# A change to a kernel

A Trainium2 kernel in raw Bass. Each change is traced through the code before it is run; then its result is given, and at the end why.

## The inputs

The reference program's inputs, by name, type and shape:

~~~text
x: float32 [4, 256, 256]
ctx_2048: float32 [4, 1601, 256]
mask_BxSx4224_bf0: bool [4, 256, 528]
L0_attn_w_qkv: float32 [768, 256]
L0_attn_w_out: float32 [256, 256]
L0_xattn_wq: float32 [256, 256]
L0_xattn_wk: float32 [256, 256]
L0_xattn_wv: float32 [256, 256]
L0_xattn_wo: float32 [256, 256]
L0_ffn_w_gate: float32 [1024, 256]
L0_ffn_w_up: float32 [1024, 256]
L0_ffn_w_down: float32 [256, 1024]
L1_attn_Wq: float32 [256, 2048]
L1_attn_Wkvc: float32 [256, 64]
L1_attn_Wkdec: float32 [64, 512]
L1_attn_Wvdec: float32 [64, 512]
L1_attn_Wqrope: float32 [256, 1024]
L1_attn_Wkrope: float32 [64, 256]
L1_attn_Wo: float32 [3072, 256]
L1_xattn_Wq: float32 [256, 256]
L1_xattn_Wg: float32 [256, 256]
L1_xattn_bg: float32 [256]
L1_xattn_Wkv: float32 [512, 256]
L1_xattn_Wo: float32 [256, 256]
L1_ffn_w_gate: float32 [256, 8]
L1_ffn_w1: float32 [8, 256, 512]
L1_ffn_w3: float32 [8, 256, 512]
L1_ffn_w2: float32 [8, 512, 256]
~~~

## The kernel

This version passes the check below. Parts that the changes do not touch are left out, as marked.

~~~python
import numpy as np
import concourse.bass as bass
from concourse import mybir
from contextlib import ExitStack
F32 = mybir.dt.float32
F32R = mybir.dt.float32r
BF16 = mybir.dt.bfloat16
U32 = mybir.dt.uint32
I32 = mybir.dt.int32
ACT = mybir.ActivationFunctionType
ALU = mybir.AluOpType
AX = mybir.AxisListType.X
P = 128
B, S, E = 4, 256, 256
# ... lines 15 to 22 left out
H0F = H0 // KT
# ... lines 24 to 34 left out
FF = 1024
# ... lines 36 to 90 left out
def build(nc, d, xs, ys, out):
    with ExitStack() as ctx:
        def sb(name, shape, dt=F32):
            return ctx.enter_context(nc.sbuf_tensor(name, shape, dt))
# ... lines 95 to 117 left out
        PS_S = ctx.enter_context(nc.psum_tensor("banks03", [P, 4, 512], F32))
        PS_T = ctx.enter_context(nc.psum_tensor("banks45", [P, 2, 512], F32))
        PS = [PS_S[:, n, :] for n in range(4)] + [PS_T[:, n, :] for n in range(2)]
# ... lines 121 to 127 left out
        ident16 = sb("ident16", [P, P], BF16)
        cbias = sb("cbias", [P, 3 * P], BF16)
        ones = sb("ones", [P, P])
# ... lines 131 to 147 left out
        w_ff = sb("w_ff", [P, 3, 2 * FF], BF16)
        k_lean = w_ff[0:RD, 2, :].bitcast(F32).rearrange("p (h c) -> p h c", h=H1)
# ... lines 150 to 185 left out
        sm = U3.cut(4, H0F, P)
        PT = U3.cut(2, H0F, P)
        vpad = U3.cut(2, 3, H0 * D0P)
        w_o0 = U3.cut(KT, E)
        oT = U3.cut(KT, S)
        U3.start(0)
        pair = lambda *shape: [U3.cut(*shape), U3.cut(*shape)]
        xq = pair(KT, S)
        xk = pair(KT, S)
        xv = pair(TPB, E)
        prob = U3.cut(KEYS + 1)[:, 0:KEYS]
        probT = pair(CB + TPB, P)
        ek_at = U3.at
        kf_lo = U3.cut(3, 2 * E)
        kf_at = U3.at
        kf_hi = U3.cut(2, 2 * E)
        xo = U3.cut(E)
        xoT = U3.cut(KT, P)
        fr = U3.cut(E)
        fq = U3.cut(NT, E, dt=BF16)
        U3.start(ek_at)
        m1 = U3.cut(KT, E + 2)
        U3.start(kf_at)
        m1T = U3.cut(KT, E)
        U3.start(2560)
        fqT = U3.cut(2, KT, S, dt=BF16)
        sg = U3.cut(2, 512)
        hh = U3.cut(2, FF)
        hr = U3.cut(FF)
        hq = U3.cut(2, FF, dt=BF16)
        hqT = U3.cut(2, FF // P, P, dt=BF16)
        U3.start(0)
        cT = U3.cut(2, S)
        dx = [U3.cut(2, KT, S), U3.cut(2, KT, S)]
        qe = U3.cut(3, S)
        cR = U3.cut(2, TPB, LAT)
        U3.start(4096)
        dp = U3.cut(6, 3, P)
        dpT = U3.cut(4, 3 * P)
        DO_RING = PAIRS + 2
        doT = pair(DO_RING, S)
        w_all = arena[:, 0:NE * EXP_W].rearrange("p (e w) -> p e w", e=NE)
        late = Region(NE * EXP_W, N2 + N1 + N3 - NE * EXP_W)
        eq = w_qkv[:, :, 0:2 * E]
        qf = w_ff[:, 0, :].bitcast(F32).rearrange("p (s k t) -> p s k t", s=2, k=KT)
        gate = w_x0
        before16, ones16 = w_ff[:, 1, 0:P], w_ff[:, 1, P:2 * P]
        eat = late.cut(2, KT, S)
        eav = late.cut(2, TPB, E)
        router_at = 9984 - (NE * EXP_W - N2 - N1) + B * KT * S
        late.start(0)
        xg = late.cut(2, E + 2)
        xgT = [late.cut(2, KT, P), late.cut(2, KT, P)]
        sa = late.cut(FI)
        hs = late.cut(FI)
        hT = late.cut(FM, P)
        yt = late.cut(2, E)
        mw = [w_x1[:, 0:4, :, :].rearrange("p a k e -> p (a k e)").rearrange("p (n f) -> p n f", n=2), late.cut(2, KT * FI)]
        assert late.at <= router_at
        late.start(router_at)
        rt = late.cut(NT, NE)
        rt2 = late.cut(NT, NE)
        wgt = late.cut(NT, NE)
        slots = late.cut(NT, NE)
        rtop = late.cut(NT)
        rsm = late.cut(NT)
        rsi = late.cut(NT)
        shi = late.cut(NT)
        ssm = late.cut(NT)
        w_lo, w_hi = late.cut(NT), late.cut(NT)
        rcmp = late.cut(TPB, NE, NE)
        rcm2 = late.cut(TPB, NE, NE)
        kept16 = late.cut(NT, NE, dt=BF16)
        rank = late.cut(NT, NE)
        ebase = late.cut(B, NE)
        tok_rows = late.cut(2, NT, dt=U32)
        y_ids = late.cut(Y_IDS, dt=U32)
        chosen = late.cut(NT, NE)
        etiles = late.cut(NE)
        eends = late.cut(NE)
        eskip = late.cut(NE)
        tcmp = late.cut(TILES, NE)
        tab = late.cut(2, TILES)
        table = late.cut(2, TILES, dt=I32)
        y_lo = arena[:, 0:NT * E].rearrange("p (t e) -> p t e", t=NT)
        y_hi = arena[:, NT * E:2 * NT * E].rearrange("p (t e) -> p t e", t=NT)
        mx = sb("mx", [P, 4, H0F])
        rsum = sb("rsum", [P, 4, H0F])
        rinv = sb("rinv", [P, 4, H0F])
        bmx = sb("bmx", [P, 8])
        bsum = sb("bsum", [P, 8])
        fs = sb("fs", [P, NT, 8])
        fh = sb("fh", [P, 3, 8])
        dmx = sb("dmx", [P, 8, 2])
        dsm = sb("dsm", [P, 8, 2])
        dri = sb("dri", [P, 8, 2])
        eri = sb("eri", [P, TPB, KT * HT])
        names = """ld_x ld_q0 ld_k0 ld_v0 ld_rows ld_x01 ld_ctxT ld_ctxR ld_ffn_lat ld_cbias ld_wqo ld_out
            const_set ln_var ln_rstd ln_done xT_raw xT_done
            a_q a_k a_v a_q_sb a_k_sb a_v_sb a_vmix a_s a_add a_max a_exp a_rinv a_norm
            a_pt a_pt_act a_pt_dve a_o a_o_sb a_y a_y_sb ld_rest
            b_q b_k b_v hi_part lo_part c_Thi c_Tlo c_Rhi c_Rlo wk_split b_s b_max b_exp b_t b_pt_hi b_pt b_o b_o_sb b_ot b_ot_sb b_y
            x_k x_neg x_exp x_kf x_kf_hi x_kf_lo x_m1 x_m1_sb x_m1T x_m1T_sb x_kv x_kvbd
            w_abs w_sum w_scale w_round w_tern
            f_sc f_fac f_round f_q f_qT f_qT_sb f_gu f_sig f_h f_hsc f_hround f_hq f_hqT f_hqT_sb f_y
            d_w d_w_sb d_c d_c_sb d_rot d_q d_q_sb d_s d_max d_exp d_rinv d_norm
            d_t d_t_act d_t_dve d_o d_o_sb d_o_lo d_y
            e_g e_sig e_q e_exp e_qf e_nd e_av e_avT e_at e_y
            ld_zero_exp r_set r_log r_act r_exp r_v r_kept r_count r_rows m_ids r_scat r_table
            m_x0 m_x1 m_xT m_xT_sb m_xT_lo m_w_hi m_w_lo m_g m_u m_silu m_h m_hT m_hT_sb m_y m_y_sb m_st0 m_st1
            y_got01 y_got23 y_got45 y_got67
            dve_step pool_step""".split()
        G = {n: sem(n) for n in names}
        y_got = ("y_got01", "y_got23", "y_got45", "y_got67")
        d_parts = ["x0", "w0", "w1"]
        for p in range(B * PAIRS):
            if p % PAIRS == PAIRS - 2 and p // PAIRS + 1 < B:
                d_parts.append(f"x{p // PAIRS + 1}")
            if p + 2 < PAIRS:
                d_parts.append(f"w{p + 2}")
            if 0 <= p - 3 < PAIRS:
                d_parts.append(f"o{p - 3}")
        def split_of(part):
            return 3 * B + d_parts.index(part) + 1
        def score_bank(h):
            return PS[1 + h % 3]
        def r32(a):
            if a.dtype == F32R:
                return a
            at = a.offset
            if a.tensor.name == w_x1.name:
                t, rows = w_x1_split, 5 * KT * E
            else:
                t, rows = U2_split, N2
                if at >= N2:
                    t, rows, at = U1_split, N1, at - N2
                if at >= N1 and t is U1_split:
                    t, rows, at = U3_split, N3, at - N1
            assert at < rows
            return bass.AP(t, at, [[rows, a.ap[0][1]]] + list(a.ap[1:]))
        xs_words = xs.rearrange("r w -> (r w)").unsqueeze(1)
        block = ctx.enter_context(nc.Block())
        def PS_xT(stage, b):
            return PS[7] if stage == 1 and b > 1 else (PS[6], PS[0], PS[7], PS[6])[stage]
        NG = B * GROUPS
        def on_act(n):
            return n % GROUPS in (1, 2)
        def pt_done(n):
            count = sum(on_act(i) == on_act(n) for i in range(n + 1))
            return G["a_pt_act" if on_act(n) else "a_pt_dve"], count
        @block.sync
        def _(sp):
            def load(dst, src, s):
                sp.dma_start(dst, src).then_inc(G[s], 16)
            load(xT[:, :, 0:S], d["xT"][:, :, 0:S], "ld_x")
            for n, part in enumerate(("ld_q0", "ld_k0", "ld_v0")):
                load(w_qkv[:, :, n * E:(n + 1) * E], d["w_qkv"][:, :, n * E:(n + 1) * E], part)
                if n == 1:
                    load(cst[:, 0:C_BLK], d["cst"][:, 0:C_BLK], "ld_k0")
            load(xT[:, :, S:B * S], d["xT"][:, :, S:B * S], "ld_rest")
            load(w_o0, d["w_o0"], "ld_rest")
            load(x_row[:, :, :], d["x"].rearrange("(t p) e -> p t e", p=P), "ld_rows")
            load(cst[:, C_BLK:C_N], d["cst"][:, C_BLK:C_N], "ld_rows")
            for n in range(4):
                load(w_x0[:, n, :, :], d[f"w_x0_{n}"], "ld_x01")
            def load_ctxT(b):
                load(ctxT[LO], d["ctxT"][b], "ld_ctxT")
            def load_ctxR(b):
                src = d["ctx"][b]
                load(ctxR[LO][:, 0:CB - 1, 0:E], src[0:(CB - 1) * P, :].rearrange("(t p) e -> p t e", p=P), "ld_ctxR")
                load(ctxR[LO][0:CLAST, CB - 1, 0:E], src[(CB - 1) * P:CTX, :], "ld_ctxR")
            load_ctxT(0)
            load_ctxR(0)
            for n in range(5):
                load(w_x1[:, n, :, :], d[f"w_x1_{n}"], "ld_x01")
            load(bg[:, :], d["bg"], "ld_x01")
            for n in range(3):
                load(w_f32[:, n, :], d[f"w_f{n}"], "ld_ffn_lat")
            sp.wait_ge(G["const_set"], 6)
# ... lines 365 to 420 left out
        def _(pool):
            g = nc.gpsimd
            g.memset(ones[:, :], 1.0).then_inc(G["const_set"], 1)
            g.memset(vpad, 0.0).then_inc(G["const_set"], 1)
            g.memset(magic[:, :], MAGIC).then_inc(G["const_set"], 1)
            g.memset(mhalf[:, :], -0.5).then_inc(G["const_set"], 1)
            pool.wait_ge(G["const_set"], 2)
            g.tensor_scalar(r32(ctxR[LO][:, :, E:E + 2]), ones[:, 0:2 * CB].rearrange("p (t c) -> p t c", t=CB), 0.0, None, ALU.mult).then_inc(G["const_set"], 1)
            g.memset(zeros, 0.0).then_inc(G["const_set"], 1)
            pool.wait_ge(G["ld_k0"], 32)
            g.tensor_copy(ident16[:, :], ident).then_inc(G["const_set"], 1)
# ... lines 432 to 451 left out
            for n in range(NG):
# ... lines 453 to 462 left out
                g.tensor_tensor(sm[:, n % 4, :, :], sm[:, n % 4, :, :],
                                rinv[:, n % 4, :].unsqueeze(2).broadcast_to([P, H0F, P]), ALU.mult).then_inc(G["a_norm"], 1)
            pool.wait_ge(G["ld_zero_exp"], 16 * (NE + 1))
            g.tensor_scalar(r32(ctxR[HI][:, :, E:E + 2]), ones[:, 0:2 * CB].rearrange("p (t c) -> p t c", t=CB), 1.0, None, ALU.mult).then_inc(G["const_set"], 1)
            pool.wait_ge(G["ld_rows"], 32)
            for c in range(TOPK):
                g.tensor_copy(x_ids[:, :, E + c], cst[:, C_TOK + c * NT:C_TOK + (c + 1) * NT]).then_inc(G["const_set"], 1)
# ... lines 470 to 494 left out
            g.tensor_scalar(bg[:, :], bg[:, :], 0.5, None, ALU.mult).then_inc(G["const_set"], 1)
# ... lines 496 to 511 left out
            def r_scatter(b):
                pool.wait_ge(G["r_rows"], 2 * b + 2)
                pool.wait_ge(G["ln_done"], 4 * NT + 2 * b + 2)
                if b == 0:
                    pool.wait_ge(G["const_set"], 10)
# ... lines 517 to 554 left out
        def _(act):
# ... lines 556 to 573 left out
            def a_values(b):
                act.wait_ge(G["a_v"], b + 1)
                if b == 0:
                    act.wait_ge(G["const_set"], 2)
# ... lines 578 to 593 left out
            for n in range(NG):
                b, i = divmod(n, GROUPS)
                act.wait_ge(G["a_max"], n + 1)
                for h in range(H0F):
                    a.activation(sm[:, n % 4, h, :], sm[:, n % 4, h, :], ACT.Exp, bias=mx[:, n % 4, h:h + 1],
                                 accum_out=rsum[:, n % 4, h:h + 1]).then_inc(G["a_exp"], 1)
# ... lines 600 to 790 left out
            def e_gate(b):
                act.wait_ge(G["e_g"], b + 1)
                if b == 0:
                    act.wait_ge(G["const_set"], 11)
# ... lines 795 to 812 left out
            def d_exp(h):
                act.wait_ge(G["d_max"], 2 * h + 2)
                for j, (at, z) in enumerate(((0, 1), (1, 3))):
                    a.activation(dp[:, h % 6, at:z, :], score_bank(h)[:, at * P:z * P].rearrange("p (c k) -> p c k", k=P), ACT.Exp,
                                 bias=dmx[:, h % 8, j:j + 1], accum_out=dsm[:, h % 8, j:j + 1]).then_inc(G["d_exp"], 1)
# ... lines 818 to 923 left out
        def _(dve):
# ... lines 925 to 956 left out
                v.tensor_reduce(mx[:, n % 4, :], sm[:, n % 4, :, :], AX, ALU.max, negate=True).then_inc(G["a_max"], 1)
            def a_rinv(n):
                dve.wait_ge(G["a_exp"], H0F * (n + 1))
                v.reciprocal(rinv[:, n % 4, :], rsum[:, n % 4, :]).then_inc(G["a_rinv"], 1)
# ... lines 961 to 1046 left out
            dve.wait_ge(G["const_set"], 4)
# ... lines 1048 to 1065 left out
            def w_quant(n):
# ... lines 1067 to 1070 left out
                v.tensor_scalar(w_ff[:, n, :], w_f32[:, n, :], -1.0, None, ALU.max).then_inc(G["w_tern"], 1)
# ... lines 1072 to 1202 left out
            def d_rinv(p):
                for h in (2 * p, 2 * p + 1):
                    dve.wait_ge(G["d_exp"], 2 * h + 2)
                    v.reciprocal(dri[:, h % 8, :], dsm[:, h % 8, :]).then_inc(G["d_rinv"], 1)
# ... lines 1207 to 1327 left out
            v.tensor_scalar(ones16, ones[:, :], float(ROW_W), None, ALU.mult).then_inc(G["r_set"], 1)
# ... lines 1329 to 1433 left out
        def _(pe):
            def mm(o, w, x, start=True, stop=True, **k):
                return nc.tensor.matmul(o, w, x, start=start, stop=stop, **k)
            def project(o, w, x):
                for k in range(KT):
                    ins = mm(o, w(k), x(k), start=k == 0, stop=k == KT - 1)
                return ins
            def to_xT(stage, b):
                pe.wait_ge(G["ln_done"], (0, 2, 3, 4)[stage] * NT + 2 * b + 2)
                for k in range(KT):
                    for t in range(TPB):
                        ins = mm(PS_xT(stage, b)[:, k * S + t * P:k * S + (t + 1) * P], x_row[:, 2 * b + t, k * P:(k + 1) * P],
# ... lines 1446 to 1475 left out
            def a_scores(n):
# ... lines 1477 to 1483 left out
                for r in range(QUADS):
                    at = slice(r * D0P, (r + 1) * D0P)
                    for c in range(1 + t):
# ... lines 1487 to 1489 left out
                        ins = mm(PS[r][c * wide:(c + 1) * wide, 0:2 * P], q, kx_window(at, b, f, first, second),
# ... lines 1491 to 1497 left out
            def a_transpose(n):
# ... lines 1499 to 1501 left out
                for h in range(H0F):
                    ins = mm(PS[4 + h // 4][:, h % 4 * P:(h % 4 + 1) * P], sm[:, n % 4, h, :], ident, is_transpose=True)
                ins.then_inc(G["a_pt"], 1)
            def a_output(n):
# ... lines 1506 to 1516 left out
                for w, lo, hi in ((0, 0, P),) if t == 0 else ((2, P, P + WIN), (1, P + WIN, S)):
                    for j in range(2):
                        for r in range(QUADS):
                            h = 2 * r + j
                            at = (H0F * f + h) * D0P
                            ins = mm(PS[7][r * D0P:(r + 1) * D0P, f * S + lo:f * S + hi], vpad[:, b % 2, w, at:at + D0P],
# ... lines 1523 to 1530 left out
            def split(o, w, x, start=True, stop=True):
                mm(o, r32(w[HI]), r32(x[HI]), start=start, stop=False)
                mm(o, r32(w[HI]), r32(x[LO]), start=False, stop=False)
                return mm(o, r32(w[LO]), r32(x[HI]), start=False, stop=stop)
# ... lines 1535 to 1575 left out
            def b_transpose(u, c):
# ... lines 1577 to 1582 left out
                for j in range(4 if c < 3 else 3):
                    n = 4 * c + j
                    lo, hi = key_block(n)
                    ins = mm(PS[4 + c % 2][0:hi - lo, j * P:(j + 1) * P], prob[:, lo:hi], ident, is_transpose=True)
# ... lines 1587 to 1604 left out
            def b_outT(u):
# ... lines 1606 to 1608 left out
                for k in range(KT):
                    ins = mm(PS[7 if u % 2 else 6][:, k * P:(k + 1) * P], xo[:, k * P:(k + 1) * P], ident, is_transpose=True)
# ... lines 1611 to 1614 left out
                ins.then_inc(G["b_y"], 1)
            def x_keys(b):
                wk = lambda k: [w_x1[:, 0, k, :], wk_hi[:, k, :]]
                def key_fill(c):
                    if c < 2:
                        if b > 0:
                            pe.wait_ge(G["b_pt"], 8 * b)
                        else:
                            pe.wait_ge(*pt_done(NG - 1))
                    elif c < 4:
                        pe.wait_ge(G["b_exp"], 8 * b + c - 1)
                    else:
                        pe.wait_ge(G["x_kf"], CP * b + c - 3)
                    for t in range(2 * c, min(2 * c + 2, CB)):
                        rows = P if t < CB - 1 else CLAST
                        for k in range(KT):
                            ins = split(PS[KBANKS[c % 4]][0:rows, t % 2 * E:(t % 2 + 1) * E],
                                        [ctxT[i][:, k, t * P:t * P + rows] for i in (LO, HI)], wk(k), start=k == 0, stop=k == KT - 1)
                    ins.then_inc(G["x_k"], 1)
                if b == 0:
                    pe.wait_ge(G["wk_split"], 2)
                for c in range(4):
                    key_fill(c)
                if b == 0:
                    pe.wait_ge(G["xT_done"], B - 1)
                    to_xT(0, B - 1)
                    pe.wait_ge(G["xT_done"], B)
                    pe.wait_ge(G["const_set"], 8)
                else:
                    pe.wait_ge(G["w_scale"], b)
                pe.wait_ge(G["ln_var"], NT + 2 * b)
                for c in range(CP):
                    n = CP * b + c
                    for i, (at, z) in enumerate(RBLOCKS):
                        if 2 * c == at:
                            pe.wait_ge(G["c_Rlo"], NR * b + i + 1)
                    if c == CP - 1:
                        pe.wait_ge(G["c_Rlo"], NR * (b + 1))
                    pe.wait_ge(G["x_kf_lo"], n + 1)
                    for t in range(2 * c, min(2 * c + 2, CB)):
                        rows = P if t < CB - 1 else CLAST
                        for h in range(KT):
                            at = t % 2 * E + h * P
                            ins = split(PS[6 + h][:, 0:E + 2], [kf_lo[0:rows, n % 3, at:at + P], kf_hi[0:rows, n % 2, at:at + P]],
                                        [ctxR[i][0:rows, t, :] for i in (LO, HI)], start=t == 0, stop=t == CB - 1)
                    ins.then_inc(G["x_m1"], 1)
                    if c + 4 < CP:
                        key_fill(c + 4)
            def x_transpose(b):
                pe.wait_ge(G["x_m1_sb"], 2 * b + 2)
                for k in range(KT):
                    for h in range(KT):
                        ins = mm(PS[6][:, k * S + h * P:k * S + (h + 1) * P], m1[:, h, k * P:(k + 1) * P], ident, is_transpose=True)
                ins.then_inc(G["x_m1T"], 1)
            def x_values(b):
                pe.wait_ge(G["x_m1T_sb"], b + 1)
                for h in range(KT):
                    ins = project(PS[6][:, h * P:(h + 1) * P], lambda k: m1T[:, k, h * P:(h + 1) * P],
                                  lambda k: w_x1[:, 1, k, h * P:(h + 1) * P])
                ins.then_inc(G["x_kv"], 1)
            def f_transpose(b):
                pe.wait_ge(G["f_q"], 2 * b + 2)
                if b == 0:
                    pe.wait_ge(G["b_exp"], 8 * NT // 2)
                else:
                    pe.wait_ge(G["f_qT_sb"], b)
                o = PS[0][:, 0:S].bitcast(BF16)
                for k in range(KT):
                    for t in range(TPB):
                        ins = mm(o[:, k * S + t * P:k * S + (t + 1) * P], fq[:, TPB * b + t, k * P:(k + 1) * P], ident16[:, :], is_transpose=True)
                ins.then_inc(G["f_qT"], 1)
            def f_gate_up(t):
                b, j = divmod(t, TPB)
                pe.wait_ge(G["f_qT_sb"], b + 1)
                for c in range(2):
                    for n in range(2):
                        if t > 0:
                            pe.wait_ge(*((G["f_sig"], 2 * t + c - 1) if n == 0 else (G["f_h"], 2 * t + c - 1)))
                        if t == 0 and (n, c) == (1, 1):
                            pe.wait_ge(G["b_pt"], 4 * NT)
                        ins = project(PS[1 + 2 * c + n][:, :], lambda k: fqT[:, b % 2, k, j * P:(j + 1) * P],
                                      lambda k: w_ff[:, n, k * FF + c * 512:k * FF + (c + 1) * 512])
                        ins.then_inc(G["f_gu"], 1)
            pe.wait_ge(G["ld_x"], 16)
            pe.wait_ge(G["ld_q0"], 16)
            a_query(0)
            a_key(0)
            for n in range(NG + 2):
                b, i = divmod(n, GROUPS)
                if n == 0:
                    a_value(0)
                    pe.wait_ge(G["ld_k0"], 32)
                if n < NG:
                    a_scores(n)
                if i == 0 and 0 < b < B:
                    a_value(b)
                if i == 1 and b + 1 < B:
                    if b == 0:
                        pe.wait_ge(G["ld_rest"], 32)
                    a_query(b + 1)
                if i == 2 and b + 1 < B:
                    a_key(b + 1)
                if i == 3 and b > 0:
                    a_project_out(b - 1)
                if i == 3 and b >= 2:
                    if b + 1 < B:
                        pe.wait_ge(G["a_k_sb"], 2 * (b + 2))
                    else:
                        pe.wait_ge(G["a_v_sb"], b + 1)
                    to_xT(0, b - 2)
                if i == 0 and n > 0:
                    a_output(n - 4)
                if n >= 3 and (n - 3) % GROUPS > 0:
                    a_output(n - 3)
                if n >= 2:
                    a_transpose(n - 2)
                if n == NG:
                    b_project_q(0)
                    b_project_k(0)
            b_project_v(0)
            for b in range(B):
                for c in range(4):
                    b_score(2 * b, c)
                if b == 0:
                    a_output(NG - 1)
                    pe.wait_ge(G["xT_done"], B - 2)
                    to_xT(0, B - 2)
                    a_project_out(B - 1)
                if b > 0:
                    b_project_out(2 * b - 1)
                    pe.wait_ge(G["w_abs"], b)
                    pe.wait_ge(G["ln_var"], NT + 2 * b - 1)
                    mm(PS[6][:, 0:1], ones[:, :], wabs[:, b - 1:b]).then_inc(G["w_sum"], 1)
                x_keys(b)
                for c in range(4):
                    b_transpose(2 * b, c)
                    b_score(2 * b + 1, c)
                x_transpose(b)
                b_values(2 * b)
                x_values(b)
                for c in range(4):
                    b_transpose(2 * b + 1, c)
                    if c == 1 and b + 1 < B:
                        b_project_q(b + 1)
                if b + 1 < B:
                    b_project_k(b + 1)
                b_outT(2 * b)
                b_values(2 * b + 1)
                if b + 1 < B:
                    b_project_v(b + 1)
                b_project_out(2 * b)
                if b + 1 < B:
                    b_outT(2 * b + 1)
            f_transpose(0)
            b_outT(2 * B - 1)
            f_gate_up(0)
            b_project_out(2 * B - 1)
            def f_hiddenT(t):
                pe.wait_ge(G["f_hq"], t + 1)
                if t == 0:
                    pe.wait_ge(G["b_pt"], 4 * NT)
                else:
                    pe.wait_ge(G["f_hqT_sb"], t)
                o = PS[5][:, :].bitcast(BF16)
                for k in range(FF // P):
                    ins = mm(o[:, k * P:(k + 1) * P], hq[:, t % 2, k * P:(k + 1) * P], ident16[:, :], is_transpose=True)
                ins.then_inc(G["f_hqT"], 1)
            def f_down(t):
                pe.wait_ge(G["f_hqT_sb"], t + 1)
                pe.wait_ge(G["ln_var"], 2 * NT - 1 if t == 0 else 2 * NT + t)
                for k in range(FF // P):
                    ins = mm(PS[6][:, 0:E], hqT[:, t % 2, k, :], w_ff[:, 2, k * E:(k + 1) * E], start=k == 0, stop=k == FF // P - 1)
                ins.then_inc(G["f_y"], 1)
            def d_fold(t):
# ... lines 1789 to 1797 left out
                for i in range(2):
                    mm(half(i, 0), w_kd[:, g, :], w_qT[:, 2 * t + i, :], stop=False)
                for i in range(2):
                    mm(half(i, 0), k_turn[:, 2 * t + i, :], w_qrT[:, 2 * t + i, :], start=False)
                for i in range(2):
                    ins = mm(half(i, E), w_vd[:, g, :], w_oh[:, 2 * t + i, :])
                ins.then_inc(G["d_w"], 1)
            def d_turn_back(t):
                pe.wait_ge(G["d_w_sb"], 3 * t + 2)
                for k in range(KT):
                    ins = mm(PS[7][:, k * P:(k + 1) * P], w_mapT[:, k * P:(k + 1) * P], ident, is_transpose=True)
# ... lines 1809 to 1860 left out
            def d_mask(p):
                for h in (2 * p, 2 * p + 1):
# ... lines 1863 to 1867 left out
                    mm(diagonal, ident16[:, :], cbias[:, 0:P].unsqueeze(1).broadcast_to([P, TPB, P]), stop=False)
            def d_scores(p):
# ... lines 1870 to 1872 left out
                for t in reversed(range(TPB)):
                    for i in range(2):
                        at = slice(i * LAT, (i + 1) * LAT)
                        ins = mm(score_bank(2 * p + i)[:, t * P:(2 * t + 1) * P], qe[at, p % 3, t * P:(t + 1) * P],
# ... lines 1877 to 1880 left out
            def d_transpose(h):
# ... lines 1882 to 1886 left out
                for c in range(3):
                    ins = mm(PS[4 + h % 2][:, c * P:(c + 1) * P], dp[:, h % 6, c, :], ident, is_transpose=True)
                ins.then_inc(G["d_t"], 1)
            def d_values(p):
# ... lines 1891 to 1898 left out
                for t in range(TPB):
                    for h in (2 * p, 2 * p + 1):
                        o = PS[6][(h % 2) * LAT:(h % 2 + 1) * LAT, :]
                        ins = mm(o[:, t * P:S], cR[:, b % 2, t, :], dpT[:, h % 4, t * S:(2 + t) * P], start=t == 0, stop=t == 1)
                ins.then_inc(G["d_o"], 1)
            def d_out(t):
                b = t // TPB
                pe.wait_ge(G["d_o_lo"], PAIRS * (b + 1))
                pe.wait_ge(G["lo_part"], split_of(f"o{PAIRS - 1}"))
                if t % TPB == 0 and b > 0:
                    pe.wait_ge(G["xT_done"], 2 * B + b)
                if t % TPB == 1 and t < NT - 1:
                    pe.wait_ge(G["ln_var"], 3 * NT + t)
                y = PS[6][:, 0:E] if t == NT - 1 else PS[7][:, t % TPB * E:(t % TPB + 1) * E]
                for i in range(PAIRS):
                    ins = split(y,
                                [o[:, (PAIRS * b + i) % DO_RING, t % TPB * P:(t % TPB + 1) * P] for o in doT],
                                [w[:, i, :] for w in (w_vo, w_vh)], start=i == 0, stop=i == PAIRS - 1)
                ins.then_inc(G["d_y"], 1)
            def e_feature_rows(bank, b, n, s):
                pe.wait_ge(G["xT_done"], 2 * B + b + 1)
                for f in range(KT):
                    ins = project(PS[bank][:, f * S:(f + 1) * S], lambda k: w_x1[:, n, k, f * P:(f + 1) * P],
                                  lambda k: xT[:, k, b * S:(b + 1) * S])
                ins.then_inc(G[s], 1)
            def e_gate(b):
                if b == 0:
                    pe.wait_ge(G["d_exp"], 4 * NP - 4)
                elif b == 1:
                    pe.wait_ge(G["xT_done"], 3 * B)
                elif b == 2:
                    pe.wait_ge(G["r_act"], 1)
                elif b == 3:
                    pe.wait_ge(G["r_act"], 2)
                e_feature_rows(GATE_BANKS[b], b, 3, "e_g")
            def e_query(b):
                pe.wait_ge(*((G["d_q_sb"], NP) if b == 0 else (G["d_exp"], 4 * NP) if b == 1 else (G["e_qf"], b)))
                e_feature_rows(QUERY_BANKS[b], b, 2, "e_q")
            def e_attend(b):
                pe.wait_ge(G["e_qf"], b + 1)
                if b == 0:
                    pe.wait_ge(G["d_t_act"], NP)
                    pe.wait_ge(G["d_t_dve"], NP)
                else:
                    pe.wait_ge(G["e_av"], 2 * b)
                for t in range(TPB):
                    for f in range(KT):
                        ins = mm(PS[4 + t][:, f * (P + HT):(f + 1) * (P + HT)], qf[:, b % 2, f, t * P:(t + 1) * P], kvd[:, b, f, :])
                    ins.then_inc(G["e_nd"], 1)
            def e_transpose(b):
                pe.wait_ge(G["e_av"], 2 * b + 2)
                pe.wait_ge(*((G["e_at"], b) if b else (G["e_sig"], 2)))
                for k in range(KT):
                    for t in range(TPB):
                        ins = mm(PS[2][:, k * S + t * P:k * S + (t + 1) * P], eav[:, b % 2, t, k * P:(k + 1) * P], ident, is_transpose=True)
                ins.then_inc(G["e_avT"], 1)
            def e_out(b):
                pe.wait_ge(G["e_at"], b + 1)
                pe.wait_ge(*((G["ln_var"], 4 * NT + 2 * b) if b else (G["d_exp"], 4 * NP - 2)))
                for t in range(TPB):
                    ins = project(PS[3][:, t * E:(t + 1) * E], lambda k: eat[:, b % 2, k, t * P:(t + 1) * P], lambda k: w_x1[:, 4, k, :])
                ins.then_inc(G["e_y"], 1)
            def r_logits(b):
                pe.wait_ge(G["xT_done"], 3 * B + b + 1)
                pe.wait_ge(G["e_sig"], (4, 6, 8, 8)[b])
                if b > 0:
                    pe.wait_ge(G["r_act"], b)
                for t in range(TPB):
                    ins = project(PS[7][:, t * NE:(t + 1) * NE], lambda k: xT[:, k, b * S + t * P:b * S + (t + 1) * P],
                                  lambda k: w_rt[:, k, :])
                ins.then_inc(G["r_log"], 1)
            def r_count(b):
                pe.wait_ge(G["r_kept"], b + 1)
                if b > 0:
                    pe.wait_ge(G["r_rows"], 2 * b)
                else:
                    pe.wait_ge(G["r_set"], 2)
                count = PS[0][:, 0:(TPB + 1) * NE].rearrange("p (u e) -> p u e", e=NE)
                for t in range(TPB):
                    kept = kept16[:, 2 * b + t, :].unsqueeze(1)
                    mm(count[:, t + 1:, :], ones16, kept.broadcast_to([P, TPB - t, NE]), start=t == 0, stop=False)
                for t in range(TPB):
                    ins = mm(count[:, t, :], before16, kept16[:, 2 * b + t, :], start=False, stop=t == TPB - 1)
                ins.then_inc(G["r_count"], 1)
            pe.wait_ge(G["ld_cbias"], 16)
            NP = B * PAIRS
            for p in range(NP + 4):
                b, q = divmod(p, PAIRS)
                if 2 <= p < NP + 2:
                    d_transpose(2 * p - 4)
                if p + 1 < NP:
                    d_query(p + 1)
                if p == NP - 1:
                    e_query(0)
                if p == NP:
                    e_gate(0)
                if p == NP + 2:
                    e_query(1)
                if p == NP + 3:
                    e_attend(0)
                if 2 <= p < NP + 2:
                    d_transpose(2 * p - 3)
                if q == 7 and b > 0:
                    pe.wait_ge(*((G["d_c_sb"], 2 * b + 4) if b + 1 < B else (G["ln_var"], 3 * NT + 2 * b)))
                    to_xT(2, b - 1)
                if p < NP:
                    d_mask(p)
                    d_scores(p)
                if 3 <= p < NP + 3:
                    d_values(p - 3)
                if p in (1, 2):
                    pe.wait_ge(*((G["d_c_sb"], 2) if p == 1 else (G["xT_done"], 2 * B - 1)))
                    to_xT(1, B - 3 + p)
                if q == 3 and b > 0:
                    d_out(2 * (b - 1))
                if p == NP + 3:
                    e_transpose(0)
                if q == (4 if p < NP else 3) and b > 0:
                    d_out(2 * (b - 1) + 1)
                if q == 5 and b + 1 < B:
                    d_latent(b + 1)
            e_out(0)
            e_attend(1)
            e_query(2)
            to_xT(2, B - 1)
            e_gate(1)
            e_transpose(1)
            to_xT(3, 0)
            e_out(1)
            r_logits(0)
            e_attend(2)
            e_query(3)
            e_gate(2)
            r_count(0)
            e_transpose(2)
            pe.wait_ge(G["xT_done"], 3 * B + 1)
            to_xT(3, 1)
            r_logits(1)
            e_out(2)
            e_attend(3)
            e_gate(3)
            r_count(1)
            e_transpose(3)
            pe.wait_ge(G["xT_done"], 3 * B + 2)
            to_xT(3, 2)
            e_out(3)
            r_logits(2)
            r_count(2)
            pe.wait_ge(G["xT_done"], 3 * B + 3)
            to_xT(3, 3)
            r_logits(3)
            r_count(3)
            def expert(i):
                return pe.value_load(table[0:1, 0, bass.ds(i, 1)], min_val=0, max_val=NE - 1)
            def m_tokens(slot, count):
                pe.wait_ge(G[f"m_x{slot}"], count)
                for k in range(KT):
                    ins = mm(PS[5][:, k * P:(k + 1) * P], xg[:, slot, k * P:(k + 1) * P], ident, is_transpose=True)
                ins.then_inc(G["m_xT"], 1)
            def m_half(i, n, slot, s):
                pe.wait_ge(G["m_w_lo"], i * 2 + n + 1)
                for k in range(KT):
                    ins = split(PS[n][:, :], [x[:, slot, k, :] for x in xgT], [w[:, n, k * FI:(k + 1) * FI] for w in mw],
                                start=k == 0, stop=k == KT - 1)
                ins.then_inc(G[s], 1)
            def m_hiddenT(i):
                pe.wait_ge(G["m_h"], i + 1)
                for m in range(FM):
                    ins = mm(PS[2][:, m * P:(m + 1) * P], hs[:, m * P:(m + 1) * P], ident, is_transpose=True)
                ins.then_inc(G["m_hT"], 1)
            def m_down(i, e, free=True):
                pe.wait_ge(G["m_hT_sb"], i + 1)
                if free:
                    pe.wait_ge(G["m_y_sb"], i)
                for m in range(FM):
                    at = 2 * KT * FI + m * E
                    ins = mm(PS[4][:, 0:E], hT[:, m, :], w_all[:, bass.ds(e, 1), at:at + E], start=m == 0, stop=m == FM - 1)
                ins.then_inc(G["m_y"], 1)
            def m_step(i, h, slot, first=False, last=False, free=True):
                pe.wait_ge(G["m_xT_lo"], i + 1)
                m_half(i, 0, slot, "m_g")
                if not first:
                    m_hiddenT(i - 1)
                if not last:
                    m_tokens(1 - slot, (h + (2 if slot else 1)) * 16)
                m_half(i, 1, slot, "m_u")
                if not first:
                    m_down(i - 1, expert(i - 1), free)
            pe.wait_ge(G["ld_zero_exp"], 16 * (2 * NE + 1))
            pe.wait_ge(G["r_table"], 1)
            m_tokens(0, 16)
            m_step(0, 0, 0, first=True)
            m_step(1, 0, 1, free=False)
            m_step(2, 1, 0)
            with pe.Fori(1, TILES // 2 - 1) as h:
                m_step(h * 2 + 1, h, 1)
                m_step(h * 2 + 2, h + 1, 0)
            m_step(TILES - 2, TILES // 2 - 1, 1)
            m_step(TILES - 1, TILES // 2, 0, last=True)
            m_hiddenT(TILES - 1)
            m_down(TILES - 1, expert(TILES - 1))
def pack(w):
    return np.ascontiguousarray(w.reshape(-1, P, w.shape[1]).transpose(1, 0, 2))
def kernel(**inputs):
    import concourse.bacc as bacc
    from concourse.bass_utils import run_bass_kernel_spmd as run
    i = {k: np.asarray(v) for k, v in inputs.items() if k != "mask_BxSx4224_bf0"}
    x = i["x"].reshape(B * S, E)
    a = {"x": x, "xT": pack(x.T), "cst": constants(), "cbias": causal_bias()}
    a["w_qkv"] = pack(i["L0_attn_w_qkv"].T)
    a["w_o0"] = pack(i["L0_attn_w_out"].T)
    for n, k in enumerate("qkvo"):
        a[f"w_x0_{n}"] = pack(i[f"L0_xattn_w{k}"].T)
    a["ctx"] = i["ctx_2048"]
    a["ctxT"] = np.ascontiguousarray(i["ctx_2048"].transpose(0, 2, 1).reshape(B, KT, P, CTX).transpose(0, 2, 1, 3))
    wkv = i["L1_xattn_Wkv"]
    for n, w in enumerate((wkv[:E], wkv[E:], i["L1_xattn_Wq"], i["L1_xattn_Wg"], i["L1_xattn_Wo"])):
        a[f"w_x1_{n}"] = pack(w.T)
    a["bg"] = np.ascontiguousarray(i["L1_xattn_bg"].reshape(KT, P).T)
    for n, k in enumerate(("gate", "up", "down")):
        a[f"w_f{n}"] = pack(i[f"L0_ffn_w_{k}"].T).reshape(P, 2 * FF)
    a["w_kvc"] = pack(np.concatenate([i["L1_attn_Wkvc"]] * 2, axis=1))
    halves = lambda w, h: w.reshape(-1, h, RH, 2).transpose(0, 1, 3, 2).reshape(-1, h, RD)
    w_kr = halves(i["L1_attn_Wkrope"], KV1).transpose(2, 1, 0)
    a["w_krT"] = np.ascontiguousarray(np.stack([w_kr, np.concatenate([w_kr[RH:], w_kr[:RH]])], axis=1))
    a["w_kd"] = np.ascontiguousarray(i["L1_attn_Wkdec"].reshape(LAT, KV1, HD).transpose(2, 1, 0))
    a["w_vd"] = np.ascontiguousarray(i["L1_attn_Wvdec"].reshape(LAT, KV1, HD).transpose(2, 1, 0))
    a["w_rt"] = pack(i["L1_ffn_w_gate"])
    a["w_qT"] = np.ascontiguousarray(i["L1_attn_Wq"].reshape(E, H1, HD).transpose(2, 1, 0))
    a["w_qrT"] = np.ascontiguousarray(halves(i["L1_attn_Wqrope"], H1).transpose(2, 1, 0))
    a["w_oh"] = np.ascontiguousarray(i["L1_attn_Wo"].reshape(H1, HD + RD, E)[:, :HD].transpose(1, 0, 2))
    per = lambda w: w.reshape(NE, -1, P, w.shape[2]).transpose(2, 0, 1, 3).reshape(P, NE, -1)
    a["w_exp"] = np.concatenate([per(i[f"L1_ffn_w{n}"]) for n in (1, 3, 2)], axis=2)
    nc = bacc.Bacc("TRN2", target_bir_lowering=False, num_devices=1)
    dr = {k: nc.dram_tensor(f"in_{k}", v.shape, F32, kind="ExternalInput").ap() for k, v in a.items()}
    out = nc.dram_tensor("out", (B * S, E), F32, kind="ExternalOutput").ap()
    xs = nc.dram_tensor("xs", (ROWS, E + 2), F32, kind="Internal").ap()
    ys = nc.dram_tensor("ys", (1 + TOPK * TOKENS, E), F32, kind="Internal").ap()
    build(nc, dr, xs, ys, out)
    r = run(nc, [{f"in_{k}": v for k, v in a.items()}], core_ids=[0])
    return r.results[0]["out"].reshape(B, S, E)
~~~

## The check

Each version is built for the chip and then run in the instruction-level simulator with its race detector on. The run must end, and the outputs must be finite and agree with the reference within bounds. A version can fail by a data race, a semaphore race, a deadlock, NaN or inf, wrong values, a read of memory that it has not written, or a refusal by the build. The simulator fills memory that was never written with NaN and refuses most reads of bytes that still belong to an earlier tile.

## Change 1, to the kernel above

~~~diff
--- before.py
+++ after.py
@@ -270,14 +270,14 @@
         y_lo = arena[:, 0:NT * E].rearrange("p (t e) -> p t e", t=NT)
         y_hi = arena[:, NT * E:2 * NT * E].rearrange("p (t e) -> p t e", t=NT)
         mx = sb("mx", [P, 4, H0F])
-        rsum = sb("rsum", [P, 4, H0F])
         rinv = sb("rinv", [P, 4, H0F])
         bmx = sb("bmx", [P, 8])
         bsum = sb("bsum", [P, 8])
         fs = sb("fs", [P, NT, 8])
         fh = sb("fh", [P, 3, 8])
         dmx = sb("dmx", [P, 8, 2])
-        dsm = sb("dsm", [P, 8, 2])
+        rsum = PS[0][:, 2 * P:2 * P + 4 * H0F].rearrange("p (n h) -> p n h", n=4)
+        dsm = PS[0][:, S:S + 16].rearrange("p (h j) -> p h j", h=8)
         dri = sb("dri", [P, 8, 2])
         eri = sb("eri", [P, TPB, KT * HT])
         names = """ld_x ld_q0 ld_k0 ld_v0 ld_rows ld_x01 ld_ctxT ld_ctxR ld_ffn_lat ld_cbias ld_wqo ld_out
~~~

### Trace

1. The single hunk removes SBUF tensors `rsum` `[P, 4, H0F]` and `dsm` `[P, 8, 2]`. New `rsum` is `PS[0][:, 2*P:2*P+4*H0F]` viewed `[P, 4, H0F]`; new `dsm` is `PS[0][:, S:S+16]` viewed `[P, 8, 2]`. Both sit in bank 0. No semaphore, wait or instruction changes.

2. Shapes. `a_transpose` writes `PS[4 + h // 4]` for `h in range(H0F)`, and `a_output` uses `h = 2 * r + j` over four quads, so H0F = 8. `rsum` covers columns 256 to 287 and `dsm` columns 256 to 271, both inside the 512 fp32 columns of the bank. `PS` is built before this line and the split `(n h)` is 4 by 8. The indexing in `rsum[:, n % 4, h:h + 1]` and `dsm[:, h % 8, j:j + 1]` still fits.

3. Is each operand legal? `rsum` and `dsm` are written by ScalarE through `accum_out` in fp32 and read by VectorE `reciprocal` in fp32. The Trainium skill's PSUM page lets both engines read and write PSUM with 4-byte dtypes. GpSimd reads `rinv`, which stays in SBUF, so the engine without PSUM access is not involved. This closes.

4. Do `rsum` and `dsm` overwrite each other? They overlap in columns 256 to 271. `rsum` belongs to the stage-0 loop over `NG`, and `dsm` to the later pair loop over `NP`. Each value is written by its own Exp before its own reciprocal: `a_rinv(n)` waits `a_exp >= 8*(n+1)`, and `d_rinv` waits `d_exp >= 2*h+2`. The two stages are far apart in the printed PE order, so this pair is not the leading concern.

5. Who else uses bank 0 in stage 0? `a_scores(n)` has `for r in range(QUADS)` and writes `PS[r][c*wide:(c+1)*wide, 0:2*P]`. With r = 0 that is bank 0, columns 0 to 255, for every n. The bytes are disjoint from 256 to 287. A `start` matmul clears bits rather than data, so scores do not erase the sums. Is disjointness enough? The PSUM page says two engines on one bank and quadrant collide even at different columns, reads included, and must be ordered by bank.

6. First trips. PE issues `a_scores(0)`, then `a_scores(1)`, then `a_scores(2)` before `a_transpose(0)`. ScalarE waits `a_max >= 1` and runs eight Exps on `sm[:, 0, h, :]`, each now writing one `rsum` column in bank 0 and raising `a_exp` to 8. The Exp input is SBUF, so the score banks had been emptied before it. What held `a_scores(1)` had only to protect the score bytes, which the addition into `sm` releases before the maximum. Bank 0 then receives scores of group 1 from PE while ScalarE writes sums of group 0.

7. Middle trip, n = 5. `a_scores(5)` follows `a_transpose(2)` in PE order. The transpose needs normalised group 2; it carries nothing about the Exps of group 4. ScalarE may be writing `rsum[:, 0, :]` for group 4, and VectorE reading `rsum` in `a_rinv(3)`, while PE writes quad 0. The four slots of `sm`, `mx` and `rsum` exist for that overlap. The last trip, n = NG - 1, has the same form against group NG - 2.

8. Could the omitted lines 1477 to 1483 wait on `a_exp`? They are not printed. Such a wait would protect only `rsum`, which was in SBUF in the passing code, and would still leave the reciprocal unordered. The diff adds no wait there.

9. A second pair: the score-to-`sm` step must read bank 0 for group n+1. If VectorE does it, ScalarE may write bank 0 for group n meanwhile. VectorE's maximum of n releases ScalarE, and nothing printed after it holds VectorE for `a_exp` before it takes group n+1. Those addition lines are omitted, so this remains secondary.

10. Stage D, `dsm`. `score_bank(h)` gives banks 1 to 3, transposes take 4 and 5, values take 6, outputs take 7. The bank of `d_query` is not printed. `PS_xT(1, b)` with b of 0 or 1 gives `PS[0]`, columns 0 to 511, but its calls are omitted; the printed stage-1 calls use b = 2 and 3, hence `PS[7]`. `r_count` writes bank 0 only late. No firm finding here.

11. Weighing: the layout fits and the operands are legal. The earliest fault is in stage 0, where PE score writes to bank 0 have no visible order against ScalarE sum writes and VectorE sum reads for the previous groups. The forecast is a PSUM bank conflict reported as a data race, with the unseen waits of `a_scores` as the remaining doubt.

Verdict before the run: it fails with a data race (chance of passing: 7 in 100).

### Result

The version failed with a data race.

~~~text
PsumBankConflict: PSUM bank conflict (core 0): Activation WRITE(banks03) and the earlier DVE READ(banks03) both use PSUM bank 0, partitions 0-31, and nothing orders them: the earlier instruction is DVE instruction #3 and engine Activation is only synchronized with DVE instructions through #2.
Prior Instruction I-2599 : DVE TensorTensor wait:S[a_s]>=2 out=[dt.float32@arena_set+23352:[[32568, 128], [1, 1024]]] in=[dt.float32@banks03_set:[[2048, 128], [512, 4], [1, 256]], dt.float32@cst_set+256:[[673, 128], [0, 4], [0, 2], [1, 128]]] op=AluOpType.add  update:S[a_add]++1
Current Instruction I-1090 : ACT Activation wait:S[a_max]>=1 out=[dt.float32@arena_set+22328:[[32568, 128], [1, 128]], dt.float32@banks03_set+256:[[2048, 128], [1, 1]]] in=[dt.float32@arena_set+22328:[[32568, 128], [1, 128]], dt.float32@mx_set:[[32, 128], [1, 1]], 1, 0] func=ActivationFunctionType.Exp  update:S[a_exp]++1
~~~

## Trying a fix

Step 9: I-2599, `a_s` >= 2, reads `PS[0]` for group 1; I-1090, `a_max` >= 1, writes `rsum`. VectorE's #3 precedes group 0's reciprocal, so serialising deadlocks: `rsum` returns to SBUF. `dsm`, likely meeting `d_query` in bank 0, needs ordered PSUM: its pair's odd score bank.

~~~diff
--- before.py
+++ after.py
@@ -277,6 +277,5 @@
         fh = sb("fh", [P, 3, 8])
         dmx = sb("dmx", [P, 8, 2])
-        rsum = PS[0][:, 2 * P:2 * P + 4 * H0F].rearrange("p (n h) -> p n h", n=4)
-        dsm = PS[0][:, S:S + 16].rearrange("p (h j) -> p h j", h=8)
+        rsum = sb("rsum", [P, 4, H0F])
         dri = sb("dri", [P, 8, 2])
         eri = sb("eri", [P, TPB, KT * HT])
@@ -310,4 +309,7 @@
         def score_bank(h):
             return PS[1 + h % 3]
+        def dsm(h):
+            at = 3 * P + h % 2 * 2
+            return score_bank(h | 1)[:, at:at + 2]
         def r32(a):
             if a.dtype == F32R:
@@ -812,8 +814,8 @@
                              scale=1.0 / CAP).then_inc(G["r_act"], 1)
             def d_exp(h):
-                act.wait_ge(G["d_max"], 2 * h + 2)
+                act.wait_ge(G["d_max"], 2 * (h | 1) + 2)
                 for j, (at, z) in enumerate(((0, 1), (1, 3))):
                     a.activation(dp[:, h % 6, at:z, :], score_bank(h)[:, at * P:z * P].rearrange("p (c k) -> p c k", k=P), ACT.Exp,
-                                 bias=dmx[:, h % 8, j:j + 1], accum_out=dsm[:, h % 8, j:j + 1]).then_inc(G["d_exp"], 1)
+                                 bias=dmx[:, h % 8, j:j + 1], accum_out=dsm(h)[:, j:j + 1]).then_inc(G["d_exp"], 1)
             NP = B * PAIRS
             for p in range(NP + 4):
@@ -1203,6 +1205,6 @@
             def d_rinv(p):
                 for h in (2 * p, 2 * p + 1):
-                    dve.wait_ge(G["d_exp"], 2 * h + 2)
-                    v.reciprocal(dri[:, h % 8, :], dsm[:, h % 8, :]).then_inc(G["d_rinv"], 1)
+                    dve.wait_ge(G["d_exp"], 2 * (h | 1) + 2)
+                    v.reciprocal(dri[:, h % 8, :], dsm(h)).then_inc(G["d_rinv"], 1)
             def d_ln(t):
                 dve.wait_ge(G["d_y"], t + 1)
@@ -1860,4 +1862,6 @@
             d_latent(0)
             def d_mask(p):
+                if p >= 2:
+                    pe.wait_ge(G["d_rinv"], 2 * p - 2)
                 for h in (2 * p, 2 * p + 1):
                     if h < 3:
@@ -1924,5 +1928,5 @@
             def e_gate(b):
                 if b == 0:
-                    pe.wait_ge(G["d_exp"], 4 * NP - 4)
+                    pe.wait_ge(G["d_rinv"], 2 * NP - 2)
                 elif b == 1:
                     pe.wait_ge(G["xT_done"], 3 * B)
@@ -1933,5 +1937,5 @@
                 e_feature_rows(GATE_BANKS[b], b, 3, "e_g")
             def e_query(b):
-                pe.wait_ge(*((G["d_q_sb"], NP) if b == 0 else (G["d_exp"], 4 * NP) if b == 1 else (G["e_qf"], b)))
+                pe.wait_ge(*((G["d_q_sb"], NP) if b == 0 else (G["d_rinv"], 2 * NP) if b == 1 else (G["e_qf"], b)))
                 e_feature_rows(QUERY_BANKS[b], b, 2, "e_q")
             def e_attend(b):
~~~

The group sums leave PSUM, so the reported pair is gone. Each `dsm` lies past the 384 score columns; ScalarE follows all four maxima of its pair, VectorE all four Exps, and TensorE the reciprocals. Pair p's odd bank is rewritten only at pair p + 2, after that pair's printed transposes, which likely need the reciprocals already. Left-out VectorE order could still deadlock, or an unprinted use of `dsm` could refuse the build; success is more likely than failure. Chance of passing: 77 in 100.

The patched version passed the check.

The run confirms that the reported conflict is gone in the simulator; the patched version was not run on a chip. The patch cures it by taking back the move of `rsum`; only `dsm` stays in PSUM, in other banks, at the price of an even head's Exp overlapping its pair's odd maxima. The try's "so serialising deadlocks" is too broad. The message shows ScalarE reaching group 0's first Exp with VectorE only through #2, and the eight Exps have no wait between them, so holding VectorE's #3 for `a_exp` >= 8 closes no cycle. A cycle would come from making TensorE's scores of group 1 wait for group 0's reciprocal, which VectorE issues after #3. No ordered form of `rsum` in bank 0 was run. `dsm` against `d_query` in bank 0 was a guess at left-out lines, untested. "after that pair's printed transposes" fails for `e_gate(0)`, which precedes `d_transpose(2 * p - 3)`; its new wait covers that.

## Why change 1 failed

The columns are disjoint, but the deciding rule, stated by both the message and the Trainium skill's PSUM page, is bank and quadrant, not byte address. The same Exps and adds stand in the passing kernel, where the SBUF `rsum` kept ScalarE's sums out of the bank that VectorE reads.

On a chip the results can be wrong when the accesses overlap in time. The PSUM page measures `PSUM_COLLISION` for ScalarE writes against VectorE reads, and says colliding reads mostly return wrong data, so the scores would suffer. That overlap was not run here.

The trace in hindsight. The forecast was right, but its leading pair was not the reported one. Step 5 set the deciding rule, and step 9 described the actual pair, which the message settles at n = 0.

Step 11 names another pair than the reported one in "The earliest fault is in stage 0, where PE score writes": the first reported conflict is the VectorE read of group 1's scores against ScalarE's write.

Step 6 is false for the reported run in "Bank 0 then receives scores of group 1 from PE while ScalarE writes sums of group 0": I-2599 waits for `a_s` >= 2 and comes before I-1090, so group 1's scores were already in bank 0. Steps 6 to 8 rested on the unprinted waits of `a_scores`; whether those waits order the PE pair stays unsettled. Step 9 left open whether VectorE does the add, which the message confirms. Step 10 is too broad in "outputs take 7": `d_out` writes `PS[6]` when `t == NT - 1`; this does not touch bank 0 and changes nothing in the forecast. Whether `dsm` in bank 0 would also have failed stays untested, since the patched version moves it to the score banks. H0F = 8 in step 2 agrees with the `mx_set` row of 32.

To carry over. When a result moves into unused columns of a PSUM bank, list every access to that bank, including those that run a group ahead, and check that any two from different engines in the same bank and quadrant are ordered, whichever columns they touch.
